# A change to a kernel

A Trainium2 kernel in raw Bass. Each change is traced through the code before it is run; then its result is given, and at the end why.

## The inputs

From the reference program:

~~~python
kernel_name = 'mk_decoder_preln_d2_seqx_r4_7f8960'
~~~

The reference program's inputs, by name, type and shape:

~~~text
x: float32 [16, 512, 256]
ctx_1024: float32 [16, 64, 256]
fside_BxSxS2_0: float32 [16, 512, 64]
mask_BxSxS2_bf1: bool [16, 512, 64]
mask_BxSxS2_ik1: int32 [16, 512, 64]
L0_attn_norm_w: float32 [256]
L0_attn_A_w: float32 [256, 256]
L0_attn_A_b: float32 [256]
L0_attn_B_w: float32 [256, 256]
L0_attn_C_w: float32 [256, 256]
L0_attn_D_w: float32 [256, 256]
L0_attn_out_w: float32 [256, 256]
L0_attn_out_b: float32 [256]
L0_xattn_Wq: float32 [256, 256]
L0_xattn_bq: float32 [256]
L0_xattn_Wk: float32 [256, 256]
L0_xattn_bk: float32 [256]
L0_xattn_Wv: float32 [256, 256]
L0_xattn_bv: float32 [256]
L0_xattn_Wo: float32 [256, 256]
L0_xattn_bo: float32 [256]
L0_ffn_W: float32 [256, 256]
L0_ffn_b: float32 [256]
L0_ffn_V_r: float32 [256, 32]
L0_ffn_C: float32 [256, 32]
L1_attn_W_ih: float32 [80, 256]
L1_attn_W_hh: float32 [80, 20]
L1_attn_b_ih: float32 [80]
L1_attn_b_hh: float32 [80]
L1_attn_W_mu: float32 [3, 20]
L1_attn_b_mu: float32 [3]
L1_attn_W_sig: float32 [1, 20]
L1_attn_b_sig: float32 [1]
L1_xattn_wq_k: float32 [256, 256]
L1_xattn_wq_b: float32 [256]
L1_xattn_wk_k: float32 [256, 256]
L1_xattn_wk_b: float32 [256]
L1_xattn_wv_k: float32 [256, 256]
L1_xattn_wv_b: float32 [256]
L1_xattn_wo_k: float32 [256, 256]
L1_xattn_wo_b: float32 [256]
L1_ffn_w_router: float32 [8, 256]
L1_ffn_w_fc: float32 [8, 128, 256]
L1_ffn_w_proj: float32 [8, 256, 128]
~~~

## The kernel

This version passes the check below. Parts that the changes do not touch are left out, as marked.

~~~python
from contextlib import ExitStack
import concourse.bass as bass
from concourse import mybir
ALU = mybir.AluOpType
ACT = mybir.ActivationFunctionType
F32 = mybir.dt.float32
BF16 = mybir.dt.bfloat16
I32 = mybir.dt.int32
AX_X = mybir.AxisListType.X
P = 128
B, S, D = 16, 512, 256
SK, H = 64, 16
GB = 4
NC_, NG = S // P, B // GB
NT = GB * P
NH = D // P
NP = H // 2
HD = D // H
PE_ = 20
NE = 8
STEPS = P // NG
EPS = 1e-5
FMAX = 3.3895313892515355e38
VW = 2 * HD + 2
LAYER0_UNITS = (12, 4)
T = NC_ * B * P
TILE_SLOTS, OUT_SLOTS = 10, 5
TILES = (40, 24, 16, 16)
FIRST_TILE = (0, 40, 64, 80, 96)
SETTLED = (2 * NG, 3 * NG, 3 * NG + 2, NC_ * NG)
STORED = (2 * B * P, 3 * B * P, (3 * B + B // 2) * P, T)
ROOM = (32, 16, 8, 8)
BASE = (0, 304, 464, 544)
ID_ROWS = 79872
def bodies(stage):
    return NG // 2 if stage < 2 or stage > NC_ else NG
def lane_unit(lane, stage, r):
    if stage < 2:
        return 0, stage, 2 * r + lane, 2 * stage + r, 2 * stage + r
    if stage == NC_ + 1:
        n = 3 * NG * lane + r
        return 1, NC_ - 1, 2 * r + 1 - lane, n, LAYER0_UNITS[lane] + n
    if lane == 0:
        return 0, stage, r, NG * (stage - 1) + r, NG * (stage - 1) + r
    return 1, stage - 2, r, NG * (stage - 2) + r, NG * (stage - 2) + LAYER0_UNITS[1] + r
def chunks_done(lane, c):
    return 2 * min(c + 1, 2) + (NG * max(c - 1, 0) if lane == 0 else 0)
def phase_of(q, c):
    return max(c - 1, 0) if c < NC_ - 1 else 2 + (q >= SETTLED[2])
def tiles_in(stage, r):
    phase = 0 if stage == NC_ else 3 if stage > NC_ + 1 else 1 + r
    return phase, TILES[phase] // (NG if phase == 0 else 1)
LANES = [[lane_unit(lane, stage, r) for stage in range(NC_ + 2) if lane or stage != NC_ for r in range(bodies(stage))]
         for lane in range(2)]
class LayerNorm:
    def __init__(self, lane, sb, sem):
        name, self.first = f"ln{lane}", LAYER0_UNITS[lane]
        self.stats, self.mv = sb(f"{name}_stats", [P, GB, 6]), sb(f"{name}_mv", [P, GB, 2])
        self.ve, self.rstd = sb(f"{name}_ve", [P, 2, GB]), sb(f"{name}_rstd", [P, 2, GB])
        self.tmp = sb(f"{name}_tmp", [P, 4, GB])
        self.shift = sb(f"{name}_shift", [P, GB])
        self.offset = sem(f"{name}_offset")
        self.small, self.inv = sem(f"{name}_small"), sem(f"{name}_inv")
        self.normed_act, self.normed_dve = sem(f"{name}_normed_act"), sem(f"{name}_normed_dve")
        self.turned, self.landed = sem(f"{name}_turned"), sem(f"{name}_landed")
    def before(self, layer, n, k):
        return 4 * n + k if layer == 0 else 4 * self.first + 2 * n + k - 4
    def before_small(self, layer, n, k):
        return 26 * n + (0, 11, 16, 21)[k] if layer == 0 else 26 * self.first + 10 * n + 5 * (k - 4)
    def before_roots(self, layer, n, k):
        return 5 * n + (0, 2, 3, 4)[k] if layer == 0 else 5 * self.first + 3 * n + k - 4
class Scan:
    def __init__(self, lane, sem):
        self.x_load, self.base_ready, self.p_ready = sem(f"x_load{lane}"), sem(f"base_ready{lane}"), sem(f"p_ready{lane}")
        self.t_act, self.u_ready = sem(f"t_act{lane}"), sem(f"u_ready{lane}")
        self.s_small = sem(f"s_small{lane}")
        self.g_ready, self.projected, self.x_ready = sem(f"g_ready{lane}"), sem(f"projected{lane}"), sem(f"x_ready{lane}")
        self.f_base = sem(f"f_base{lane}")
        self.xg_ready = sem(f"xg_ready{lane}")
        self.x3_store, self.xln_store = sem(f"x3_store{lane}"), sem(f"xln_store{lane}")
class Position:
    def __init__(self, lane, sb, sem):
        name = f"pos{lane}"
        self.x3_load, self.x5_store = sem(f"{name}_x3_load"), sem(f"{name}_x5_store")
        self.history = [sem(f"{name}_history{i}") for i in range(2)]
        self.acted, self.masked, self.turned = sem(f"{name}_acted"), sem(f"{name}_masked"), sem(f"{name}_turned")
        self.landed, self.context = sem(f"{name}_landed"), sem(f"{name}_context")
        self.root, self.x4 = sem(f"{name}_root"), sem(f"{name}_x4")
        self.squares, self.nrm = sb(f"{name}_squares", [P, GB]), sb(f"{name}_nrm", [P, 2, GB])
class Attention:
    def __init__(self, name, sem):
        self.turns, self.lands, self.kbd = sem(f"{name}_turns"), sem(f"{name}_lands"), sem(f"{name}_kbd")
        self.scores, self.top = sem(f"{name}_scores"), sem(f"{name}_top")
        self.exped, self.summed = sem(f"{name}_exped"), sem(f"{name}_summed")
        self.gated, self.turned, self.exT = sem(f"{name}_gated"), sem(f"{name}_turned"), sem(f"{name}_exT")
        self.pv, self.inv, self.o = sem(f"{name}_pv"), sem(f"{name}_inv"), sem(f"{name}_o")
        self.base, self.done, self.v_load = sem(f"{name}_base"), sem(f"{name}_done"), sem(f"{name}_v_load")
        self.m_load, self.neg = sem(f"{name}_m_load"), sem(f"{name}_neg")
class Tiles:
    def __init__(self, name, sb):
        self.xres, self.xnat = sb(f"{name}_xres", [P, GB, D]), sb(f"{name}_xnat", [P, GB, D])
        self.xT, self.qT = sb(f"{name}_xT", [P, NH, NT]), sb(f"{name}_qT", [P, NH, NT])
        self.kg = sb(f"{name}_kg", [P, NH, GB, SK])
        self.kbd = [sb(f"{name}_kbd{i}", [P, NH, NE, SK]) for i in range(2)]
        self.vg = sb(f"{name}_vg", [P, GB, NP * VW])
        self.scratch = sb(f"{name}_scratch", [P, 3 * NH * GB * (P + 1)])
        self.ex = [self.scratch[:, i * H * SK:(i + 1) * H * SK].rearrange("p (a k) -> p a k", a=H) for i in range(2)]
        self.exT = self.scratch[:, 2 * H * SK:3 * H * SK].rearrange("p (j a t) -> p j a t", j=2, a=4)
        self.mx, self.sums, self.rs = sb(f"{name}_mx", [P, 4, NE]), sb(f"{name}_sums", [P, 4, NE]), sb(f"{name}_rs", [P, 4, NE])
        self.neg = sb(f"{name}_neg", [P, GB, SK], BF16)
def positive(value):
    return not (isinstance(value, int) and value <= 0)
def norm_steps(k, after, rms=False):
    steps = [("dve", "stat", 2 * k + h, 1.2, after[h:h + 1]) for h in range(2)]
    steps += [("pool", "root", k, 1.0, [("stat", 2 * k + 1)])]
    if rms:
        steps += [("dve", "rms", 0, 1.2, [("root", k)]), ("pool", "root", 9, 1.0, [("rms", 0)])]
    steps += [("dve", "offset", k, 0.35 if rms else 0.2, [("root", 9 if rms else k)])]
    steps += [("act", "norm", 2 * k, 1.2, [("offset", k)]), ("dve", "norm", 2 * k + 1, 1.0, [("offset", k)])]
    steps += [("pe", "turn", 2 * k + h, 0.45, [("norm", 2 * k + h)]) for h in range(2)]
    steps += [("act", "land", 2 * k + h, 0.6, [("turn", 2 * k + 1)]) for h in range(2)]
    return steps
def attention_steps(l, k, one_bank=True):
    steps = [("pe", "query", h, 1.7, [("land", 2 * k + 1)]) for h in range(2)]
    steps += [("act", "qland", h, 0.7, [("query", h)]) for h in range(2)]
    steps += [("dve", "neg", 0, 0.3, [])]
    for u in range(2 * GB):
        steps += [
            ("pool", "keys", u, 1.07, [("score", u - 4)]),
            ("pe", "score", u, 1.1, [("qland", u % 2), ("keys", u), ("neg", 0), ("exp", 4 * (u - 2) + 3)]),
            ("dve", "max", u, 0.65, [("score", u), ("exp", 4 * (u - 4) + 3)])]
        steps += [("act", "exp", 4 * u + e, 0.45, [("max", u), ("pturn", u - 4)])
                  for e in range(4)]
        if l == 1:
            steps += [("dve", "sums", u, 0.88, [("exp", 4 * u + 3), ("o", u - 4)]), ("pool", "gate", u, 1.27, [("sums", u)])]
        steps += [
            ("pe", "pturn", u, 0.45, [("gate", u) if l else ("exp", 4 * u + 3), ("o" if one_bank else "pland", u - 1)]),
            ("act", "pland", u, 0.6, [("pturn", u), ("pv", u - 2)]),
            ("pe", "pv", u, 0.8, [("pland", u), ("o", u - 1)]),
            ("dve", "o", u, 0.2 if l else 0.45, [("pv", u)] + ([("sums", u)] if l else []))]
    steps += [("pool", "orow", 0, 2.3, [("keys", 7)])]
    steps += [("pe", "oturn", h, 0.45, [("o", 4 * h + 3), ("exp", 31)]) for h in range(2)]
    steps += [("act", "oland", h, 0.6, [("oturn", 1)]) for h in range(2)]
    steps += [("pe", "proj", h, 1.75, [("oland", 1)]) for h in range(2)]
    steps += [("dve", "add", h, 0.7, [("proj", h), ("orow", 0)]) for h in range(2)]
    return steps
def layer0_steps():
    steps = norm_steps(0, [], rms=True)
    steps += [("act", "base", 0, 2.4, [("rms", 0)]), ("pool", "brow", 0, 2.3, [("base", 0)]),
              ("sp", "loadx", 0, 0.1, [("base", 0), ("norm", 1)]), ("dve", "carryin", 0, 0.3, [])]
    before = [[], [], [], [("tanh", 0)], [("u", 0)], [("tanh", 1)], [("tanh", 2)], [("tanh", 3)]]
# ... lines 152 to 162 left out
    steps += norm_steps(2, [("add", 0), ("add", 1)])
# ... lines 164 to 170 left out
def row_steps():
    steps = [("pe", "rows", i, 1.3, []) for i in range(NG)]
    steps += [("dve", "rows", 5, 1.0, [("rows", 3)]), ("act", "rows", 4, 0.25, [("rows", 5)]), ("pe", "rows", 6, 0.4, [("rows", 4)]),
              ("act", "rows", 7, 0.3, [("rows", 6)]), ("dve", "rows", 8, 0.45, [("rows", 7)]), ("pe", "rows", 9, 0.3, [("rows", 8)]),
              ("dve", "rows", 10, 0.6, [("rows", 9), ("rows", 4)])]
    return steps
def layer1_steps(c, rows, one_bank, behind=None):
    steps = row_steps() if rows else []
    steps += [("sp", "loadx3", 0, 0.1, [])]
# ... lines 180 to 196 left out
    steps += norm_steps(5, [("add", 0), ("add", 1)])
# ... lines 198 to 203 left out
    steps = []
# ... lines 205 to 223 left out
def lstm_steps(count):
    steps = [("pool", "slots", k, 0.55, [("gates", 8 * k - 13)]) for k in range(count // 8)]
    for s in range(count):
        steps += [("pe", "gates", s, 0.34, [("state", s - 1), ("slots", s // 8)]), ("act", "tanh", s, 0.37, [("gates", s)]),
                  ("dve", "cell", s, 0.5, [("tanh", s)]), ("act", "tcell", s, 0.15, [("cell", s)]),
                  ("dve", "state", s, 0.17 if s % 8 < 7 else 0.6, [("tcell", s)])]
    return steps
HOPS = {"pe": 0.15, "act": 0.08, "dve": 0.08, "pool": 0.1, "sp": 0.2, "dma": 7.0, "clock": 0.0}
PACE = {0: (4.0, 0.4), 1: (16.0, 0.6), 2: (4.0, 0.3), 3: (0.0, 0.4), 4: (-18.0, 0.35), 5: (22.0, 0.4), 6: (0.0, 0.4)}
HALVED = ("product", "query", "out", "proj", "ffn", "gated", "base")
TILE_EVERY = (8.5, 4.5, 6.5, 0.5)
TILE_LAG = (0.5, 3.0, 8.0, 0.1)
IDLE, FILL, WARM = 0.3, 0.9, (0, 1, 2, 3, 4, 6)
def planned(stage, rows):
    spreads = range(72, 152, 8) if 1 <= stage <= NC_ else (0,)
    return min((planned_at(stage, rows, spread, window) for spread in spreads for window in (0.2, PACE[stage][1])), key=lambda plan: plan[0])[1]
# ... lines 240 to 252 left out
    steps, after, last = {}, {}, {}
    for stream, found in streams.items():
        for engine, family, index, takes, needs in found:
# ... lines 256 to 268 left out
        steps[key] = (engine, takes, needs)
# ... lines 270 to 273 left out
    def remaining(key):
        if key not in rest:
            rest[key] = steps[key][1] + HOPS[steps[key][0]] + max([remaining(x) for x in after.get(key, [])], default=0.0)
        return rest[key]
# ... lines 278 to 313 left out
PLANS = {(stage, rows): planned(stage, rows) for stage in range(NC_ + 3) for rows in (False, True)
         if 2 <= stage < NC_ + 2 or not rows}
def positions(lane, c, n):
    return sum(range(1, c + 1)) * NG + (c + 1) * (n - NG * c) if lane else NC_ * n
def histories(lane, i, c, n):
    even, odd = c // 2 + 1, (c + 1) // 2
    if lane == 0:
        return (even, odd)[i % 2] * n
    return (sum(k // 2 + 1 for k in range(c)) * NG + even * (n - NG * c), sum((k + 1) // 2 for k in range(c)) * NG + odd * (n - NG * c))[i % 2]
def unit_number(lane, c, g, n):
    return NG * c + g if c == NC_ - 1 else n
def settled_before(lane, c, g, n):
    if c < NC_ - 1:
        return n
    return (0 if g == 1 else 14) if lane == 0 else (12 if g == 0 else 13)
def run_stages(engine, name, step, lstm_step, expert_step, totals):
    def body(stage, r, rows=False):
        for who, stream, family, index in PLANS[stage, rows]:
            if who == name and stream == 2:
# ... lines 333 to 349 left out
        body(stage, 0, rows=True)
# ... lines 351 to 358 left out
def decoder_program(nc, a, out):
    ctx = ExitStack()
    with ctx:
        def sb(name, shape, dt=F32):
            return ctx.enter_context(nc.sbuf_tensor(name, shape, dt))
        def ps(name, shape, dt=F32):
            return ctx.enter_context(nc.psum_tensor(name, shape, dt))
        def sem(name):
            return ctx.enter_context(nc.semaphore(name))
        x3_dram = nc.dram_tensor("x3_dram", [B, S, D], F32, kind="Internal").ap()
        xln_dram = nc.dram_tensor("xln_dram", [B, S, D], F32, kind="Internal").ap()
        k_dram = nc.dram_tensor("k_dram", [2, P, NH, B, SK], F32, kind="Internal").ap()
        v_dram = nc.dram_tensor("v_dram", [2, B, P, NP * VW], F32, kind="Internal").ap()
        id_dram = nc.dram_tensor("id_dram", [ID_ROWS, 2], I32, kind="Internal").ap()
        x5_dram = nc.dram_tensor("x5_dram", [NC_, B, P, 2 * D], F32, kind="Internal").ap()
        ident = sb("ident", [P, P])
        tri = sb("tri", [P, P])
        same = sb("same", [P, P], BF16)
        headmask = sb("headmask", [P, NE])
        rank = sb("rank", [P, NE])
        neghalf = sb("neghalf", [P, GB])
        ones_row = sb("ones_row", [1, NE])
        held = sb("held", [1, 1 + TILE_SLOTS + OUT_SLOTS])
        before = sb("before", [P, P], BF16)
        every = sb("every", [P, P], BF16)
# ... lines 384 to 399 left out
        wR = sb("wR", [P, NH, NE])
        normw = sb("normw", [P, NH])
        biasA = sb("biasA", [P, NH])
        biasQ = [sb(f"biasQ{l}", [P, NH]) for l in range(2)]
        biasK = [sb(f"biasK{l}", [P, NH]) for l in range(2)]
        biasG = sb("biasG", [96, 2])
        rowOut = sb("rowOut", [P, D])
        rowO = [sb(f"rowO{l}", [P, D]) for l in range(2)]
        rowF = sb("rowF", [P, D])
        ones = sb("ones", [P, 1])
        warm = sb("warm", [P, NT], BF16)
        R = sb("R", [P, B, 3 * P])
        slots = sb("slots", [P, STEPS + 2, B])
        gates = sb("gates", [96, B])
        uin = sb("uin", [64, B])
        carry = sb("carry", [P, NH, B])
        tiles = [Tiles(f"l{l}", sb) for l in range(2)]
# ... lines 417 to 425 left out
        tD = [sb(f"tD{lane}", [P, NT])[:, :] for lane in range(2)]
# ... lines 427 to 439 left out
        tile_f, tile_i = sb("tile_f", [1, 2, TILES[0]]), sb("tile_i", [1, 2, TILES[0]], I32)
        steps_row = sb("steps_row", [1, 2, 64])
        whole = lambda w: w[:, :, :].rearrange("p h n -> p (h n)")
        xw = [whole(w) for w in (wA, wB, wC, wD, wOut, wF, wQ[0], wO[0])]
        parts = lambda w: [w[:, i:i + 2 * D] for i in range(0, 4 * D, 2 * D)]
        xw += parts(xin[0].rearrange("p b d -> p (b d)"))
        xg = tD + [sb(f"xg{i}", [P, 2 * D])[:, :] for i in range(2, TILE_SLOTS)]
        xid = [sb(f"xid{i}", [P, 2], I32) for i in range(TILE_SLOTS)]
        xgT = [sb(f"xgT{i}", [P, D]) for i in range(2)]
        xh = [sb(f"xh{i}", [P, P]) for i in range(2)]
        xq = [sb(f"xq{i}", [P, P]) for i in range(2)]
        xy = [sb(f"xy{i}", [P, D]) for i in range(OUT_SLOTS)]
        ctxA = xln[1][:, :, :, :].rearrange("p i b d -> p (i b d)").rearrange("p (h b k) -> p h b k", h=NH, b=B)
        kv_w = [(tiles[l].xres[:, 0:NH, :], tiles[l].xres[:, NH:2 * NH, :]) for l in range(2)]
        once = tiles[0].xnat
        nobody = tiles[1].xnat[:, :, :].rearrange("p b d -> p (b d)")[:, 0:ID_ROWS // P].bitcast(I32)
        tok32 = tiles[1].xnat[:, 3, 0:2 * NC_ * B].rearrange("p (c b k) -> p c b k", c=NC_, b=B)
        before_p = tiles[1].xnat[:, 3, P:P + 1]
        posl = tiles[1].xT[0:64, 0, :].rearrange("p (c t) -> p c t", c=NC_)
        jrow = tiles[1].qT[0:1, :, :]
        KT = [tiles[l].scratch[:, 0:NH * B * SK].rearrange("p (h b k) -> p h b k", h=NH, b=B) for l in range(2)]
# ... lines 461 to 496 left out
            sem(n) for n in ("m_take", "m_turned", "m_landed", "m_hidden", "m_leaked", "m_acted", "m_expert", "m_added", "m_give"))
        o_store = [sem(f"o_store{i}") for i in range(OUT_SLOTS)]
        halves = lambda w: w.rearrange("(h p) n -> p h n", p=P)
        unit = lambda t, c, g: t[bass.ds(GB * g, GB), c * P:(c + 1) * P, :].rearrange("b t d -> t b d")
        NLOAD = 0
        loads = [
            (ident[:, :], a["c_ident"]), (tri[:, :], a["c_tri"]), (headmask[:, :], a["c_headmask"]),
            (rank[:, :], a["c_rank"]), (posl, a["c_posl"]),
            (jrow, a["c_jrow"]),
            (wA[:, :, :], halves(a["A_w"])), (wB[:, :, :], halves(a["B_w"])), (wC[:, :, :], halves(a["C_w"])),
            (wD[:, :, :], halves(a["D_w"])), (wOut[:, :, :], halves(a["out_w"])),
            (wQ[0][:, :, :], halves(a["Wq"])), (wQ[1][:, :, :], halves(a["wq_k"])),
            (wO[0][:, :, :], halves(a["Wo"])), (wO[1][:, :, :], halves(a["wo_k"])),
# ... lines 510 to 533 left out
        NLOAD = 16 * (len(loads) + len(late_loads))
        block = ctx.enter_context(nc.Block())
        @block.sync
        def _(sp):
# ... lines 538 to 545 left out
            for l in range(2):
                sp.dma_start(k_dram[l], KT[l]).then_inc(k_store, 16)
            for l in range(2):
                for b in range(B):
# ... lines 550 to 556 left out
            def load_x(lane, c, g, n):
                l0 = scans[lane]
                if n:
                    sp.wait_ge(l0.base_ready, n)
                    sp.wait_ge(ln[lane].normed_act, ln[lane].before(0, n, 0) - 3)
                    sp.wait_ge(ln[lane].normed_dve, ln[lane].before(0, n, 0) - 3)
                sp.dma_start(xin[lane], unit(a["x"], c, g)).then_inc(l0.x_load, 16)
            def load_context(lane, layer, c, g, m):
                t, w = at[lane], tiles[lane]
                if m:
                    sp.wait_ge(t.kbd, 2 * GB * m)
                    sp.wait_ge(t.pv, 2 * GB * m)
                    sp.wait_ge(t.neg, m)
                    if layer == 1 and m > LAYER0_UNITS[lane]:
                        sp.wait_ge(t.gated, 2 * GB * (m - LAYER0_UNITS[lane]))
                sp.dma_start(w.vg[:, :, :], v_dram[layer, bass.ds(GB * g, GB), :, :].rearrange("b p n -> p b n")
                             ).then_inc(t.v_load, 16)
                sp.dma_start(w.kg[:, :, :, :], k_dram[layer, :, :, bass.ds(GB * g, GB), :]).then_inc(t.m_load, 16)
                if layer == 0:
                    sp.dma_start(mask8[lane][:, :, :], unit(a["mask0"], c, g)).then_inc(t.m_load, 16)
                else:
                    sp.dma_start(mask32[lane][:, :, :], unit(a["mask1"], c, g)).then_inc(t.m_load, 16)
                    sp.dma_start(gp[lane][:, :, :], unit(a["fside"], c, g)).then_inc(t.m_load, 16)
            def load_history(lane, i, c, g, n):
                used = positions(lane, c, n) + (i - 1 if i >= 2 else 0)
                for k in range(2):
                    sp.wait_ge(scans[k].xln_store, 16 * chunks_done(k, i))
                if lane == 1 and n == 0:
                    sp.wait_ge(scans[1].base_ready, LAYER0_UNITS[1])
                    sp.wait_ge(ln[1].normed_act, ln[1].before(1, 0, 4))
                    sp.wait_ge(ln[1].normed_dve, ln[1].before(1, 0, 4))
                if positive(used):
                    sp.wait_ge(po[lane].context, used)
                sp.dma_start(xln[lane][:, i % 2, :, :], unit(xln_dram, i, g)).then_inc(po[lane].history[i % 2], 16)
            def sp_step(lane, layer, family, index, c, g, n, m):
# ... lines 592 to 598 left out
                elif family == "store":
                    sp.wait_ge(ln[lane].normed_act, ln[lane].before(1, n, 5) + 1)
                    sp.wait_ge(ln[lane].normed_dve, ln[lane].before(1, n, 5) + 1)
                    sp.dma_start(x5_dram[c, bass.ds(GB * g, GB), :, 0:D].rearrange("b t d -> t b d"), tiles[lane].xres[:, :, :]).then_inc(po[lane].x5_store, 16)
                    sp.dma_start(x5_dram[c, bass.ds(GB * g, GB), :, D:2 * D].rearrange("b t d -> t b d"), tiles[lane].xnat[:, :, :]).then_inc(po[lane].x5_store, 16)
                elif family == "loadx3":
                    if positive(n):
                        sp.wait_ge(po[lane].x5_store, 32 * n)
                    for k in range(2):
                        sp.wait_ge(scans[k].x3_store, 16 * (LAYER0_UNITS[k] if k else chunks_done(k, c)))
                    sp.dma_start(tiles[lane].xres[:, :, :], unit(x3_dram, c, g)).then_inc(po[lane].x3_load, 16)
                elif family == "history" and index < NC_:
# ... lines 611 to 623 left out
            def load_experts(first):
                for q in (first, first + 1):
                    s = q % TILE_SLOTS
                    if q >= TILE_SLOTS:
                        sp.wait_ge(m_expert, q - TILE_SLOTS + 1)
                        sp.wait_ge(o_store[(q - TILE_SLOTS) % OUT_SLOTS], 16 * ((q - TILE_SLOTS) // OUT_SLOTS + 1))
                    j = q - max(x for x in FIRST_TILE if x <= q)
                    which = sp.value_load(tile_i[0:1, 0, j:j + 1], min_val=0, max_val=NE - 1)
                    start = sp.value_load(tile_i[0:1, 1, j:j + 1], min_val=0, max_val=ID_ROWS - P)
                    sp.dma_start(xid[s][:, :], id_dram[bass.ds(start, P), :]).then_inc(m_in[s // 2], 16)
                    sp.dma_start(xw[s][:, 0:D].rearrange("p (h n) -> p h n", h=NH), halves(a["w_fc"])[:, :, bass.ds(which * P, P)]
                                 ).then_inc(m_in[s // 2], 16)
                    sp.dma_start(xw[s][:, D:2 * D], a["w_proj"][:, bass.ds(which, 1), :].rearrange("p o n -> p (o n)")).then_inc(m_in[s // 2], 16)
            for stage in range(NC_ + 3):
                for r in range(bodies(stage) if stage < NC_ + 2 else 1):
# ... lines 639 to 655 left out
        def _(pe):
# ... lines 657 to 660 left out
            pe.matmul(banks[0][1], tri[0:1, :], posl[0:1, :, :].rearrange("p c t -> p (c t)"), start=True, stop=True)
            pe.transpose(banks[0][2][:, 0:P], tri[:, :], ident[:, :]).then_inc(prep_pe, 1)
            n = 0
            for l in range(2):
# ... lines 665 to 686 left out
            def turn(l, h, src, done):
                for m in range(NH):
                    for b in (2 * h, 2 * h + 1):
                        i = pe.transpose(banks[l][m][:, b * P:(b + 1) * P], src[:, b, m * P:(m + 1) * P], ident[:, :])
                i.then_inc(done, 1)
            def project(l, b, x, w, done):
                for k in range(NH):
                    i = pe.matmul(pairs[l][:, b * D:(b + 1) * D], x[:, k, b * P:(b + 1) * P], w[:, k, :],
                                  start=(k == 0), stop=(k == NH - 1))
                if b % 2:
                    i.then_inc(done, 1)
            def attention_step(l, layer, family, i_, c, n, m):
                t, w = at[l], tiles[l]
                if family == "query":
# ... lines 701 to 705 left out
                    if k:
                        i.then_inc(t.turns, 1)
                    return
                if family == "oturn":
# ... lines 710 to 714 left out
                if family == "proj":
                    pe.wait_ge(t.lands, 4 * m + 4)
                    project(l, i_, w.xT, wO[layer], t.turns)
                    return
                u, (b, j), N = i_, divmod(i_, 2), 2 * GB * m + i_
                if family == "score":
                    if u < 2:
                        pe.wait_ge(t.lands, 4 * m + u + 1)
                    else:
                        pe.wait_ge(t.exped, N - 1)
                    if u == 0:
                        pe.wait_ge(t.neg, m + 1)
                    pe.matmul(banks[l][j], same[:, :], w.neg[:, b:b + 1, :].broadcast_to([P, NE, SK]), start=True, stop=False)
                    pe.wait_ge(t.kbd, N + 1)
                    pe.matmul(banks[l][j], w.qT[:, j, b * P:(b + 1) * P],
                              w.kbd[b % 2][:, j, :, :].rearrange("p a k -> p (a k)"), start=False, stop=True
                              ).then_inc(t.scores, 1)
                elif family == "pturn":
                    if layer == 0:
                        pe.wait_ge(t.exped, N + 1)
                    else:
                        pe.wait_ge(t.gated, 2 * GB * n + i_ + 1)
# ... lines 737 to 755 left out
            def pe_lstm(family, s, c, time, k, pieces):
                if s % 8 == 0:
                    pe.wait_ge(l_in, pieces + s // 8 + 1)
                pe.wait_ge(l_t, k + s + 1)
                pe.matmul(pg[:, 0:B], wcat[:, :], slots[:, s % STEPS, :], start=True, stop=True).then_inc(l_pe, 1)
            def pe_step(lane, layer, family, i_, c, g, n, m):
                l0 = scans[lane]
# ... lines 763 to 863 left out
            def pe_totals(phase):
                pe.wait_ge(counts_done, SETTLED[phase] + phase)
                if phase >= 2:
                    pe.wait_ge(m_added, FIRST_TILE[phase])
                pe.matmul(total_row, every[:, :], counts[:, :], start=True, stop=True).then_inc(rank_pe, 1)
                if phase == 2:
                    pe.wait_ge(table_small, 11 * phase + 1)
# ... lines 871 to 900 left out
        def _(act):
# ... lines 902 to 912 left out
            def act_lstm(family, s, c, time, k, pieces):
                if family == "tanh":
                    act.wait_ge(l_pe, k + s + 1)
                    act.activation(gates[:, :], pg[0:96, 0:B], ACT.Tanh).then_inc(l_tanh, 1)
                    act.activation(gate_in, pg[96:96 + PE_, 0:B], ACT.Tanh).then_inc(l_tanh, 1)
                else:
                    act.wait_ge(l_c, k + s + 1)
                    act.activation(tcell, cell, ACT.Tanh, scale=0.5).then_inc(l_tc, 1)
            def act_step(lane, layer, family, i_, c, g, n, m):
# ... lines 922 to 1000 left out
                elif family == "square":
# ... lines 1002 to 1006 left out
                    act.activation(wexp[lane][:, i_ * width:(i_ + 1) * width], irow[:, 0:width], ACT.Square,
                                   bias=posb[:, bass.ds(GB * g + i_, 1)], scale=posa[:, bass.ds(GB * g + i_, 1)]).then_inc(p.acted, 1)
                elif family == "weight":
                    p = po[lane]
# ... lines 1011 to 1014 left out
                elif family == "squares":
                    p = po[lane]
                    width = (c + 1) * P
                    if i_ == 0:
# ... lines 1019 to 1021 left out
                        else:
                            act.wait_ge(l0.xln_store, 16 * LAYER0_UNITS[lane])
                    else:
                        act.wait_ge(p.acted, 12 * n + 8 + i_)
# ... lines 1026 to 1038 left out
            def act_expert(family, phase, q, k, r):
                if family == "mland":
                    act.wait_ge(m_turned, q + 1)
                    if positive(q - 1):
                        act.wait_ge(m_hidden, q - 1)
                    act.activation(xgT[k % 2][:, :], x_turn(phase), ACT.Identity).then_inc(m_landed, 1)
                elif family == "mrelu":
                    act.wait_ge(m_hidden, q + 1)
                    act.activation(xh[k % 2][:, :], x_hidden(phase), ACT.Relu).then_inc(m_acted, 1)
                else:
                    act.wait_ge(m_leaked, q + 1)
                    if positive(q - 1):
                        act.wait_ge(m_expert, q - 1)
                    act.activation(xq[k % 2][:, :], xh[k % 2][:, :], ACT.Square, scale=0.5).then_inc(m_acted, 1)
            run_stages(act, "act", act_step, act_lstm, act_expert, lambda phase: None)
        @block.vector
        def _(dve):
# ... lines 1056 to 1059 left out
            dve.memset(ones_row[:, :], 1.0)
            dve.memset(ones[:, :], 1.0)
            dve.memset(every[:, :], 1.0)
            dve.memset(counts[:, :], 0.0)
            dve.memset(nobody, T)
            dve.memset(warm[:, :], 1.0)
            dve.memset(carry[:, :, :], 0.0)
            for t in xg[2:]:
                dve.memset(t, 0.0)
            dve.memset(slots[:, :, :], 0.0)
            dve.memset(R[64:128, :, :], 0.0)
            dve.memset(vg[:, :, :], 0.0).then_inc(prep_in, 1)
            dve.wait_ge(prep_in, 2)
            for b in range(GB):
# ... lines 1074 to 1096 left out
            dve.tensor_tensor(wF[:, :, :], banks[0][0][:, 0:NH * D].rearrange("p (h n) -> p h n", h=NH), wF[:, :, :],
                              ALU.add).then_inc(prep_in, 1)
            dve.tensor_reduce(before_p, tri[:, :], AX_X, ALU.add).then_inc(prep_in, 1)
            dve.wait_ge(prep_in, 5)
            for c in range(NC_):
# ... lines 1102 to 1107 left out
            dve.tensor_copy(below[:, :], banks[0][2][:, 0:P])
            dve.tensor_scalar(tok32[:, 0, 0, :], before_p.broadcast_to([P, 2]), -1.0, float(P), ALU.mult, ALU.add).then_inc(prep_in, 1)
            made = 7
            for axis, size in ((0, NC_), (1, B)):
# ... lines 1112 to 1141 left out
            def statistics(s, h, small, src):
                for b in (2 * h, 2 * h + 1):
                    i = dve.bn_stats(s.stats[:, b, :], src[:, b, :])
                i.then_inc(s.small, 1)
                dve.wait_ge(s.small, small + 2 * h + 1)
                dve.memset(s.tmp[:, 0, h:h + 1], 0.0)
                for b in (2 * h, 2 * h + 1):
                    i = dve.bn_aggr(s.mv[:, b, :], s.stats[:, b, :])
                i.then_inc(s.small, 1)
                if h:
                    dve.wait_ge(s.small, small + 4)
                    dve.tensor_scalar(s.ve[:, 0, :], s.mv[:, :, 1], EPS, None, ALU.add).then_inc(s.small, 1)
            def rms(s, small, roots):
                dve.wait_ge(s.inv, roots + 1)
                dve.tensor_tensor(s.tmp[:, 0, :], s.rstd[:, 0, :], s.rstd[:, 0, :], ALU.mult).then_inc(s.small, 1)
                dve.wait_ge(s.small, small + 6)
                dve.tensor_tensor(s.tmp[:, 1, :], s.tmp[:, 0, :], s.mv[:, :, 1], ALU.mult).then_inc(s.small, 1)
                dve.wait_ge(s.small, small + 7)
                dve.tensor_scalar(s.ve[:, 1, :], s.tmp[:, 1, :], EPS, None, ALU.add).then_inc(s.small, 1)
                dve.scalar_tensor_tensor(s.tmp[:, 2, :], s.mv[:, :, 0], -1.0, s.rstd[:, 0, :], ALU.mult, ALU.mult).then_inc(s.small, 1)
                dve.tensor_scalar(s.tmp[:, 0, :], s.rstd[:, 0, :], 1.0, None, ALU.add).then_inc(s.small, 1)
            def offset(s, scale):
                dve.scalar_tensor_tensor(s.shift[:, :], s.mv[:, :, 0], -1.0, scale, ALU.mult, ALU.mult).then_inc(s.offset, 1)
            def add_product(l, h, done):
                x = tiles[l].xres[:, 2 * h:2 * h + 2, :]
                dve.tensor_tensor(x, banks[l][h].rearrange("p (b d) -> p b d", b=2), x, ALU.add).then_inc(done, 1)
            def attention_step(l, layer, family, i_, c, n, m):
                t, w = at[l], tiles[l]
                u, (b, j), N = i_, divmod(i_, 2), 2 * GB * m + i_
                heads = slice(NE * j, NE * j + NE)
                if family == "neg":
                    if layer == 0:
                        dve.wait_ge(t.m_load, 32 * n + 32)
                        dve.tensor_scalar(w.neg[:, :, :], mask8[l][:, :, :], 1.0, -FMAX, ALU.subtract, ALU.mult).then_inc(t.neg, 1)
                    else:
                        dve.wait_ge(t.m_load, 32 * LAYER0_UNITS[l] + 48 * n + 48)
                        dve.tensor_scalar(w.neg[:, :, :], mask32[l][:, :, :], 1.0, -1e9, ALU.subtract, ALU.mult).then_inc(t.neg, 1)
                elif family == "max":
                    if u >= 4:
                        dve.wait_ge(t.exped, N - 3)
                    dve.wait_ge(t.scores, N + 1)
                    dve.tensor_reduce(w.mx[:, u % 4, :], banks[l][j].rearrange("p (a k) -> p a k", a=NE), AX_X, ALU.min).then_inc(t.top, 1)
                elif family == "sums":
# ... lines 1185 to 1190 left out
                elif family == "o":
# ... lines 1192 to 1194 left out
                    if layer == 0:
                        dve.reciprocal(rs, o[:, :, 2 * HD:VW]).then_inc(t.inv, 1)
                    dve.wait_ge(t.inv, N + 1)
                    dve.tensor_tensor(
# ... lines 1199 to 1202 left out
                elif family == "add":
                    dve.wait_ge(t.turns, 6 * m + i_ + 5)
                    if i_ == 0:
                        dve.wait_ge(t.base, m + 1)
# ... lines 1207 to 1376 left out
            def dve_expert(family, phase, q, k, r):
                written = q // OUT_SLOTS if isinstance(q, int) else 2 * r + k // OUT_SLOTS
                if family == "mleaky":
                    dve.wait_ge(m_acted, 2 * q + 1)
                    dve.tensor_tensor(xh[k % 2][:, :], x_hidden(phase), xh[k % 2][:, :], ALU.add).then_inc(m_leaked, 1)
                    return
                dve.wait_ge(m_expert, q + 1)
                if positive(q - OUT_SLOTS + 1):
                    dve.wait_ge(m_give, q - OUT_SLOTS + 1)
                    dve.wait_ge(o_store[k % OUT_SLOTS], 16 * written)
                dve.tensor_tensor(xy[k % OUT_SLOTS][:, :], x_out(phase), xg[k % TILE_SLOTS][:, 0:D], ALU.add).then_inc(m_added, 1)
# ... lines 1388 to 1432 left out
        def _(pool):
            pool.wait_ge(prep_done, 1)
            def add_row(l, row, done):
                w = tiles[l]
                pool.tensor_tensor(w.xres[:, :, :], w.xres[:, :, :],
                                   row[:, :].rearrange("p (o d) -> p o d", o=1).broadcast_to([P, GB, D]),
                                   ALU.add).then_inc(done, 1)
            def pool_lstm(family, i_, c, time, k, pieces):
                if i_ == 0:
                    for lane in range(2):
                        pool.wait_ge(scans[lane].xg_ready, chunks_done(lane, c))
                if positive(k - 24 + 8 * i_):
                    pool.wait_ge(l_pe, k - 24 + 8 * i_)
                at_ = 8 * (i_ % (STEPS // 8))
                pool.tensor_copy(slots[0:96, at_:at_ + 8, :],
                                 R[0:96, :, bass.ds((c % 3) * P + time + 8 * i_, 8)].rearrange("p b t -> p t b")
                                 ).then_inc(l_in, 1)
            def pool_step(lane, layer, family, i_, c, g, n, m):
                t, w, l0, s = at[lane], tiles[lane], scans[lane], ln[lane]
                b, j = divmod(i_, 2)
                N = 2 * GB * m + i_
# ... lines 1454 to 1468 left out
                    add_row(lane, rowOut, l0.f_base)
                elif family == "frow":
                    pool.wait_ge(s.normed_act, s.before(0, n, 3))
                    pool.wait_ge(s.normed_dve, s.before(0, n, 3))
                    add_row(lane, rowF, l0.f_base)
                elif family == "orow":
                    add_row(lane, rowO[layer], t.base)
                elif family == "keys":
                    if i_ == 0:
                        pool.wait_ge(t.m_load, 32 * n + 32 if layer == 0 else 32 * LAYER0_UNITS[lane] + 48 * n + 48)
                    if positive(N - 3):
                        pool.wait_ge(t.scores, N - 3)
                    pool.tensor_tensor(
                        w.kbd[b % 2][:, j, :, :], w.kg[:, j, b:b + 1, :].broadcast_to([P, NE, SK]),
                        headmask[:, :].rearrange("p (a o) -> p a o", o=1).broadcast_to([P, NE, SK]), ALU.mult
                    ).then_inc(t.kbd, 1)
                elif family == "gate":
                    ex = w.ex[b % 2][:, NE * j:NE * j + NE, :]
                    pool.wait_ge(t.summed, 2 * GB * n + i_ + 1)
                    pool.tensor_tensor(ex, ex, gp[lane][:, b:b + 1, :].broadcast_to([P, NE, SK]), ALU.mult).then_inc(t.gated, 1)
                elif family == "ids":
                    q = unit_number(lane, c, g, n)
# ... lines 1491 to 1505 left out
            def pool_expert(family, phase, q, k, r):
                s = k % TILE_SLOTS
                turns = q // TILE_SLOTS if isinstance(q, int) else r
                if family == "mgather":
                    if positive(q - TILE_SLOTS + 1):
                        pool.wait_ge(m_added, q - TILE_SLOTS + 1)
                    pool.wait_ge(m_in[s // 2], 96 * turns + 96)
                    pool.tensor_tensor(held[:, 1 + s:2 + s], neghalf[0:1, 0:1], neghalf[0:1, 1:2], ALU.mult).then_inc(m_take, 1)
                    stored = STORED[phase]
                    pool.indirect_dma_start(xg[s][:, :], None, rows5[0:stored], bass.IndirectOffsetOnAxis(ap=xid[s][:, 0:1], axis=0),
                                            bounds_check=stored - 1, oob_is_err=False).then_inc(m_rows[s // 2], 16)
                else:
                    pool.wait_ge(m_added, q + 1)
                    pool.tensor_tensor(held[:, 1 + TILE_SLOTS + k % OUT_SLOTS:2 + TILE_SLOTS + k % OUT_SLOTS], neghalf[0:1, 0:1], neghalf[0:1, 1:2], ALU.mult).then_inc(m_give, 1)
                    pool.indirect_dma_start(rows6, bass.IndirectOffsetOnAxis(ap=xid[s][:, 1:2], axis=0), xy[k % OUT_SLOTS][:, :], None,
                                            bounds_check=T - 1, oob_is_err=False).then_inc(o_store[k % OUT_SLOTS], 16)
            run_stages(pool, "pool", pool_step, pool_lstm, pool_expert, lambda phase: None)
def _constants():
# ... lines 1524 to 1534 left out
    return {
        "c_ident": np.eye(P, dtype=np.float32), "c_tri": (p[:, None] <= p[None, :]).astype(np.float32),
        "c_headmask": (p[:, None] // HD == np.arange(NE)[None, :]).astype(np.float32),
        "c_rank": np.tile(np.arange(NE, 0, -1, dtype=np.float32), (P, 1)),
# ... lines 1539 to 1541 left out
def kernel(**inputs):
# ... lines 1543 to 1574 left out
    for name, v in data.items():
        v = _np.ascontiguousarray(v)
        arrays[f"in_{name}"] = v
        args[name] = nc.dram_tensor(f"in_{name}", v.shape, _mybir.dt.from_np(v.dtype), kind="ExternalInput").ap()
    out = nc.dram_tensor("out_0", (B, S, D), F32, kind="ExternalOutput").ap()
# ... lines 1580 to 1583 left out
~~~

## The check

Each version is built for the chip and then run in the instruction-level simulator with its race detector on. The run must end, and the outputs must be finite and agree with the reference within bounds. A version can fail by a data race, a semaphore race, a deadlock, NaN or inf, wrong values, a read of memory that it has not written, or a refusal by the build. The simulator fills memory that was never written with NaN and refuses most reads of bytes that still belong to an earlier tile.

## Change 1, to the kernel above

~~~diff
--- before.py
+++ after.py
@@ -24,6 +24,7 @@
 VW = 2 * HD + 2
 LAYER0_UNITS = (12, 4)
 T = NC_ * B * P
+LOADS = (16 * (NE * NH + 1), 16 * (NE * NH + 2))
 TILE_SLOTS, OUT_SLOTS = 10, 5
 TILES = (40, 24, 16, 16)
 FIRST_TILE = (0, 40, 64, 80, 96)
@@ -89,7 +90,7 @@
         self.squares, self.nrm = sb(f"{name}_squares", [P, GB]), sb(f"{name}_nrm", [P, 2, GB])
 class Attention:
     def __init__(self, name, sem):
-        self.turns, self.lands, self.kbd = sem(f"{name}_turns"), sem(f"{name}_lands"), sem(f"{name}_kbd")
+        self.turns, self.lands = sem(f"{name}_turns"), sem(f"{name}_lands")
         self.scores, self.top = sem(f"{name}_scores"), sem(f"{name}_top")
         self.exped, self.summed = sem(f"{name}_exped"), sem(f"{name}_summed")
         self.gated, self.turned, self.exT = sem(f"{name}_gated"), sem(f"{name}_turned"), sem(f"{name}_exT")
@@ -100,8 +101,7 @@
     def __init__(self, name, sb):
         self.xres, self.xnat = sb(f"{name}_xres", [P, GB, D]), sb(f"{name}_xnat", [P, GB, D])
         self.xT, self.qT = sb(f"{name}_xT", [P, NH, NT]), sb(f"{name}_qT", [P, NH, NT])
-        self.kg = sb(f"{name}_kg", [P, NH, GB, SK])
-        self.kbd = [sb(f"{name}_kbd{i}", [P, NH, NE, SK]) for i in range(2)]
+        self.kbd = sb(f"{name}_kbd", [P, GB, NH, NE, SK])
         self.vg = sb(f"{name}_vg", [P, GB, NP * VW])
         self.scratch = sb(f"{name}_scratch", [P, 3 * NH * GB * (P + 1)])
         self.ex = [self.scratch[:, i * H * SK:(i + 1) * H * SK].rearrange("p (a k) -> p a k", a=H) for i in range(2)]
@@ -126,8 +126,7 @@
     steps += [("dve", "neg", 0, 0.3, [])]
     for u in range(2 * GB):
         steps += [
-            ("pool", "keys", u, 1.07, [("score", u - 4)]),
-            ("pe", "score", u, 1.1, [("qland", u % 2), ("keys", u), ("neg", 0), ("exp", 4 * (u - 2) + 3)]),
+            ("pe", "score", u, 1.1, [("qland", u % 2), ("neg", 0), ("exp", 4 * (u - 2) + 3)]),
             ("dve", "max", u, 0.65, [("score", u), ("exp", 4 * (u - 4) + 3)])]
         steps += [("act", "exp", 4 * u + e, 0.45, [("max", u), ("pturn", u - 4)])
                   for e in range(4)]
@@ -138,7 +137,7 @@
             ("act", "pland", u, 0.6, [("pturn", u), ("pv", u - 2)]),
             ("pe", "pv", u, 0.8, [("pland", u), ("o", u - 1)]),
             ("dve", "o", u, 0.2 if l else 0.45, [("pv", u)] + ([("sums", u)] if l else []))]
-    steps += [("pool", "orow", 0, 2.3, [("keys", 7)])]
+    steps += [("pool", "orow", 0, 2.3, [("score", 3)])]
     steps += [("pe", "oturn", h, 0.45, [("o", 4 * h + 3), ("exp", 31)]) for h in range(2)]
     steps += [("act", "oland", h, 0.6, [("oturn", 1)]) for h in range(2)]
     steps += [("pe", "proj", h, 1.75, [("oland", 1)]) for h in range(2)]
@@ -374,7 +373,6 @@
         ident = sb("ident", [P, P])
         tri = sb("tri", [P, P])
         same = sb("same", [P, P], BF16)
-        headmask = sb("headmask", [P, NE])
         rank = sb("rank", [P, NE])
         neghalf = sb("neghalf", [P, GB])
         ones_row = sb("ones_row", [1, NE])
@@ -403,9 +401,9 @@
         biasQ = [sb(f"biasQ{l}", [P, NH]) for l in range(2)]
         biasK = [sb(f"biasK{l}", [P, NH]) for l in range(2)]
         biasG = sb("biasG", [96, 2])
-        rowOut = sb("rowOut", [P, D])
+        rows0 = sb("rows0", [P, 2, D])
+        rowOut, rowF = rows0[:, 0, :], rows0[:, 1, :]
         rowO = [sb(f"rowO{l}", [P, D]) for l in range(2)]
-        rowF = sb("rowF", [P, D])
         ones = sb("ones", [P, 1])
         warm = sb("warm", [P, NT], BF16)
         R = sb("R", [P, B, 3 * P])
@@ -443,12 +441,12 @@
         xw = [whole(w) for w in (wA, wB, wC, wD, wOut, wF, wQ[0], wO[0])]
         parts = lambda w: [w[:, i:i + 2 * D] for i in range(0, 4 * D, 2 * D)]
         xw += parts(xin[0].rearrange("p b d -> p (b d)"))
-        xg = tD + [sb(f"xg{i}", [P, 2 * D])[:, :] for i in range(2, TILE_SLOTS)]
+        xg = tD + [rows0[:, :, :].rearrange("p i d -> p (i d)")] + [sb(f"xg{i}", [P, 2 * D])[:, :] for i in range(3, TILE_SLOTS)]
         xid = [sb(f"xid{i}", [P, 2], I32) for i in range(TILE_SLOTS)]
-        xgT = [sb(f"xgT{i}", [P, D]) for i in range(2)]
-        xh = [sb(f"xh{i}", [P, P]) for i in range(2)]
-        xq = [sb(f"xq{i}", [P, P]) for i in range(2)]
-        xy = [sb(f"xy{i}", [P, D]) for i in range(OUT_SLOTS)]
+        xgT = [R[:, OUT_SLOTS + i, P:3 * P] for i in range(2)]
+        xh = [R[:, 8, (1 + i) * P:(2 + i) * P] for i in range(2)]
+        xq = [R[:, 9, (1 + i) * P:(2 + i) * P] for i in range(2)]
+        xy = [R[:, i, P:3 * P] for i in range(OUT_SLOTS)]
         ctxA = xln[1][:, :, :, :].rearrange("p i b d -> p (i b d)").rearrange("p (h b k) -> p h b k", h=NH, b=B)
         kv_w = [(tiles[l].xres[:, 0:NH, :], tiles[l].xres[:, NH:2 * NH, :]) for l in range(2)]
         once = tiles[0].xnat
@@ -500,7 +498,7 @@
         unit = lambda t, c, g: t[bass.ds(GB * g, GB), c * P:(c + 1) * P, :].rearrange("b t d -> t b d")
         NLOAD = 0
         loads = [
-            (ident[:, :], a["c_ident"]), (tri[:, :], a["c_tri"]), (headmask[:, :], a["c_headmask"]),
+            (ident[:, :], a["c_ident"]), (tri[:, :], a["c_tri"]),
             (rank[:, :], a["c_rank"]), (posl, a["c_posl"]),
             (jrow, a["c_jrow"]),
             (wA[:, :, :], halves(a["A_w"])), (wB[:, :, :], halves(a["B_w"])), (wC[:, :, :], halves(a["C_w"])),
@@ -564,14 +562,17 @@
             def load_context(lane, layer, c, g, m):
                 t, w = at[lane], tiles[lane]
                 if m:
-                    sp.wait_ge(t.kbd, 2 * GB * m)
+                    sp.wait_ge(t.scores, 2 * GB * m)
                     sp.wait_ge(t.pv, 2 * GB * m)
                     sp.wait_ge(t.neg, m)
                     if layer == 1 and m > LAYER0_UNITS[lane]:
                         sp.wait_ge(t.gated, 2 * GB * (m - LAYER0_UNITS[lane]))
                 sp.dma_start(w.vg[:, :, :], v_dram[layer, bass.ds(GB * g, GB), :, :].rearrange("b p n -> p b n")
                              ).then_inc(t.v_load, 16)
-                sp.dma_start(w.kg[:, :, :, :], k_dram[layer, :, :, bass.ds(GB * g, GB), :]).then_inc(t.m_load, 16)
+                for e in range(NE):
+                    rows = slice(HD * e, HD * e + HD)
+                    for h in range(NH):
+                        sp.dma_start(w.kbd[rows, :, h, e, :], k_dram[layer, rows, h, bass.ds(GB * g, GB), :]).then_inc(t.m_load, 16)
                 if layer == 0:
                     sp.dma_start(mask8[lane][:, :, :], unit(a["mask0"], c, g)).then_inc(t.m_load, 16)
                 else:
@@ -725,9 +726,10 @@
                     if u == 0:
                         pe.wait_ge(t.neg, m + 1)
                     pe.matmul(banks[l][j], same[:, :], w.neg[:, b:b + 1, :].broadcast_to([P, NE, SK]), start=True, stop=False)
-                    pe.wait_ge(t.kbd, N + 1)
+                    if u == 0:
+                        pe.wait_ge(t.m_load, LOADS[0] * n + LOADS[0] if layer == 0 else LOADS[0] * LAYER0_UNITS[l] + LOADS[1] * n + LOADS[1])
                     pe.matmul(banks[l][j], w.qT[:, j, b * P:(b + 1) * P],
-                              w.kbd[b % 2][:, j, :, :].rearrange("p a k -> p (a k)"), start=False, stop=True
+                              w.kbd[:, b, j, :, :].rearrange("p a k -> p (a k)"), start=False, stop=True
                               ).then_inc(t.scores, 1)
                 elif family == "pturn":
                     if layer == 0:
@@ -1063,8 +1065,10 @@
             dve.memset(counts[:, :], 0.0)
             dve.memset(nobody, T)
             dve.memset(warm[:, :], 1.0)
+            for t in tiles:
+                dve.memset(t.kbd[:, :, :, :, :], 0.0)
             dve.memset(carry[:, :, :], 0.0)
-            for t in xg[2:]:
+            for t in xg[3:]:
                 dve.memset(t, 0.0)
             dve.memset(slots[:, :, :], 0.0)
             dve.memset(R[64:128, :, :], 0.0)
@@ -1171,10 +1175,10 @@
                 heads = slice(NE * j, NE * j + NE)
                 if family == "neg":
                     if layer == 0:
-                        dve.wait_ge(t.m_load, 32 * n + 32)
+                        dve.wait_ge(t.m_load, LOADS[0] * n + LOADS[0])
                         dve.tensor_scalar(w.neg[:, :, :], mask8[l][:, :, :], 1.0, -FMAX, ALU.subtract, ALU.mult).then_inc(t.neg, 1)
                     else:
-                        dve.wait_ge(t.m_load, 32 * LAYER0_UNITS[l] + 48 * n + 48)
+                        dve.wait_ge(t.m_load, LOADS[0] * LAYER0_UNITS[l] + LOADS[1] * n + LOADS[1])
                         dve.tensor_scalar(w.neg[:, :, :], mask32[l][:, :, :], 1.0, -1e9, ALU.subtract, ALU.mult).then_inc(t.neg, 1)
                 elif family == "max":
                     if u >= 4:
@@ -1473,15 +1477,6 @@
                     add_row(lane, rowF, l0.f_base)
                 elif family == "orow":
                     add_row(lane, rowO[layer], t.base)
-                elif family == "keys":
-                    if i_ == 0:
-                        pool.wait_ge(t.m_load, 32 * n + 32 if layer == 0 else 32 * LAYER0_UNITS[lane] + 48 * n + 48)
-                    if positive(N - 3):
-                        pool.wait_ge(t.scores, N - 3)
-                    pool.tensor_tensor(
-                        w.kbd[b % 2][:, j, :, :], w.kg[:, j, b:b + 1, :].broadcast_to([P, NE, SK]),
-                        headmask[:, :].rearrange("p (a o) -> p a o", o=1).broadcast_to([P, NE, SK]), ALU.mult
-                    ).then_inc(t.kbd, 1)
                 elif family == "gate":
                     ex = w.ex[b % 2][:, NE * j:NE * j + NE, :]
                     pool.wait_ge(t.summed, 2 * GB * n + i_ + 1)
~~~

### Trace

1. Hunks in order.
- `LOADS` constant: 16*(8*2+1)=272 and 16*(8*2+2)=288.
- `Attention`: semaphore `kbd` removed.
- `Tiles`: `kg` and the two `kbd` buffers become one `kbd` [P, 4, 2, 8, 64].
- `attention_steps`: the pool "keys" steps and the score's need of them go; "orow" now needs `("score", 3)` in the plan.
- `headmask` buffer and its load removed.
- `rowOut`, `rowF` become views of `rows0`.
- `xg[2]` aliases `rows0`; `xgT`, `xh`, `xq`, `xy` alias `R`.
- `load_context`: waits `t.scores` for `t.kbd`; 16 key DMAs straight into `kbd`.
- PE score: waits `t.m_load` at u == 0 in place of `t.kbd`.
- DVE: memset of both `kbd` to 0; the `xg` memset starts at 3.
- DVE neg: new `m_load` counts.
- Pool: "keys" branch deleted with its waits on `m_load` and `scores`.

2. Do the load counts match? Layer 0: 8*2 key DMAs plus `mask0` = 17, 17*16 = 272. Layer 1: 16 plus `mask1` plus `fside` = 18, 288. Lane 0, layer 0, n=0 waits for 272, n=1 for 544, n=11 for 3264; layer 1, n=0 waits for 12*272+288 = 3552. Several DMAs share one semaphore, but each wait is for the full total, and the next unit's loads wait for `t.scores` 8*m, which the PE reaches only after passing the m_load wait at u == 0. The counts close.

3. Is the block-diagonal content the same? The old product used `p // HD == e` with HD=16. The new DMA for e writes partitions 16e..16e+15, all GB, half h, column block e: destination [16, 4, 64], source [16, 4, 64]. For e=0 these are partitions 0-15, for e=7 partitions 112-127. All other elements keep the memset zero, since no other printed line writes `kbd`. The values agree.

4. Does the memset come before the first key DMA? The memset precedes the `vg` memset that increments `prep_in`, and `v_dram` is filled from work that follows the `vg` memset. The exact SP waits are in left-out lines. The printed order gives no sign of a gap, so nothing is held against it.

5. Is `kbd` overwritten while scores read it? SP waits `t.scores >= 8*m`, incremented by the completion of the matmul that reads it. For m=1 that is all eight scores. That closes the WAR. The matmul operand `w.kbd[:, b, j, :, :]` is 512 contiguous fp32, one PSUM bank of output, which is legal.

6. Space: each `kbd` is 16384 bytes against 2048+8192 = 10240 before, so +12288 for two. Saved: headmask 32, one `xg` 2048, `xgT` 2048, `xh` 1024, `xq` 1024, `xy` 5120 = 11296. Net growth is 992 bytes; the total cannot be formed from the printed lines.

7. The `R` aliases: `xy`, `xgT`, `xh`, `xq` lie in columns P:3P, batches 0-9. LSTM chunk c reads `(c % 3) * P`, so chunk 3 reads 0:P and chunks 1, 2 read P:3P. Experts begin in stage 4 by `tiles_in`; chunk 3 is the chunk then remaining, by the printed stage arithmetic. The column ranges are disjoint. Chunk 2's pool reads feed `l_in`, then PE, ACT and DVE before their stage 4 work, as far as the printed lines show.

8. `xg[2]` over `rows0`: `rowF` is read in "frow", whose waits use `before(0, n, 3)`, layer 0 only. Lane 0 has no unit at stage 4, and its layer 0 work ends at stage 3. Skipped out-of-bounds rows keep finite bias values. No conflict appears from the printed lines.

9. Which waits left with the pool "keys" block? `pool.wait_ge(t.m_load, ...)` and `pool.wait_ge(t.scores, N - 3)`. Two pool users stood behind them: "gate" and "orow".
Gate reads `gp`, loaded under `m_load`. It waits `t.summed`, which follows exp, max and score, and the PE passed the m_load total at u == 0. Gate closes.

10. Orow: `elif family == "orow": add_row(lane, rowO[layer], t.base)`. `add_row` does `pool.tensor_tensor(w.xres, w.xres, row, ADD)` with no wait. It reads and writes `tiles[lane].xres` in place. Does anything else order it after the layer norm that reads `xres`? The neighbour "frow" first waits `s.normed_act` and `s.normed_dve`, which shows that this add must follow both engines' norm work. Orow has neither.

11. In the old code, keys 7 for unit m waited for `t.scores >= 8*m + 7 - 3 = 8*m+4`, so scores 0 to 3 had completed. Score 0 waits on `t.lands` (4*m+1), the query landing after the query, after the turns of `xnat`, after the norms on ACT and DVE. Thus keys 7 proved that both norms had read `xres`, and orow inherited that from the pool's own order.

12. New code, layer 0, lane 0, first unit (m=0, stage 0). The lane's pool steps before orow are the norm's "root", which is placed after the statistics and before the offset. Layer 0 has no gate. After root, the norm's `("act", "norm", 2k)` and `("dve", "norm", 2k+1)` run on ACT and DVE after the offset. Orow follows root on the pool with no wait on `normed_act`, `normed_dve`, `scores` or `lands`.

13. Does the plan entry `("score", 3)` hold it back? It is a need used to place steps in `PLANS`; engines then run their own lists, and `steps` emits no semaphore wait by itself: every wait stands in the step functions, as `("keys", 7)` in the old plan did. The plan fixes only the pool's issue order relative to other pool steps. Other pool work of stage 0 belongs to the other lane, with that lane's semaphores. The Trainium skill's architecture page says the engines are independent and synchronize only through semaphores, and that unsynced access to the same memory is a real hazard. Lines 1454 to 1468 are left out, but the orow branch is printed whole and carries no wait.

14. Does layer 1 suffer too? There gate 7 is listed before orow and waits `t.summed` for its unit, hence scores and norms are behind it. Layer 1 closes; layer 0, from the first unit on, does not. The later reader, "add", waits `t.base`, so only the start side is open.

15. Forecast. Counts, contents and aliases hold as far as printed. The deleted wait on `t.scores` was the only order between the norm's reads of `xres` and the pool's in-place add in layer 0. The pool can add `rowO` while ACT and DVE still normalise `xres`; even if timing spares the values, nothing orders the accesses, and the race detector should report it in the first units.

Verdict before the run: it fails with a data race (chance of passing: 6 in 100).

### Result

The version failed with a data race.

~~~text
RaceCondition: Single-core race (core 0)
WRITE(l1_xres) without proper synchronization with prior op READ(l1_xres) which is Activation instruction #37, but this WRITE is only synchronized with Activation instructions through #36.
Prior Instruction I-13410 : ACT Activation wait:S[ln1_offset]>=2 out=[dt.float32@l1_xnat_set:[[1024, 128], [1, 256]]] in=[dt.float32@l1_xres_set:[[1024, 128], [1, 256]], dt.float32@ln1_shift_set:[[4, 128], [1, 1]], dt.float32@ln1_rstd_set:[[8, 128], [1, 1]], 0] func=ActivationFunctionType.Identity 
Current Instruction I-28405 :  PL TensorTensor out=[dt.float32@l1_xres_set:[[1024, 128], [1, 1024]]] in=[dt.float32@l1_xres_set:[[1024, 128], [1, 1024]], dt.float32@rowO0_set:[[256, 128], [0, 4], [1, 256]]] op=AluOpType.add  update:S[at1_base]++1
~~~

## Trying a fix

Step 12 found this fault, here in lane 1: ACT #37, waiting on `ln1_offset` >= 2, reads `l1_xres`, while the pool's add of `rowO0` is ordered only through #36. `orow` must wait for four scores of its unit, in both layers, replacing the count `keys` 7 supplied.

~~~diff
--- before.py
+++ after.py
@@ -1477,4 +1477,5 @@
                     add_row(lane, rowF, l0.f_base)
                 elif family == "orow":
+                    pool.wait_ge(t.scores, N + 4)
                     add_row(lane, rowO[layer], t.base)
                 elif family == "gate":
~~~

For `orow`, `i_` is 0, so `N + 4` is 8m + 4, the old count at `keys` 7. Scores follow the landings and both norms, so the add follows their reads. The plan already places `orow` after `("score", 3)`, which makes a deadlock unlikely, and no space is added. The remaining risk is a second race in the aliases of `R` and `rows0`, or in the key loads, whose early waits are partly left out. Chance of passing: 77 in 100.

The patched version passed the check.

The run confirms that the wait closes the reported race and that no other fault stopped the check; the patched version was not run on a chip. The patch cures the fault and keeps the whole change. "must wait for four scores" is too strong: score 0 alone already follows both norms by step 11, so `N + 4` restores the old threshold but is more than the norms' reads need. That both norms precede the scores rests partly on left-out lines.

## Why change 1 failed

The deciding rule comes from the message and the Trainium skill's architecture overview: engines are independent and synchronize only through semaphores, and unsynced access to the same memory is a real hazard. Before the change, the wait in `keys` 7 stood ahead of `orow` in the Pool queue. The change deleted that wait, and `orow` has none of its own, so a chip could normalise values already holding `rowO`. Corruption on a chip was not run.

The trace in hindsight. The forecast of the trace was right, and steps 9 to 13 decided it: the deleted Pool wait, its threshold, and the plan need that emits no wait. The message names the other lane than step 12 followed; the code path is the same.

Step 12: "The lane's pool steps before orow are the norm's "root"" omits the printed `("pool", "brow", 0, ...)`, which does not order the second norm's reads. Step 13 is false where it gives the other pool work of stage 0 to the other lane alone: `brow` and `frow` of the same lane are pool work of that stage too, but neither orders this add after its unit's second norm.

Steps 4, 7 and 8 rested partly on left-out lines, step 11 on the hidden query and turn waits, and step 14 on the planner's order. The patched version keeps the aliases, zeroing and counts and passes, so the doubts of steps 4, 7, 8 and 11 are settled for the simulator.

Step 14 is not settled: `orow` needs only `("score", 3)` in the plan, and the planner lines that would show whether being listed after gate 7 fixes the issue order are left out. The patched version waits in both layers, so it no longer depends on that order.

To carry over. When a block is deleted from an in-order engine's queue, list its semaphore waits and check each later step on that engine, above all in-place writes that have no wait of their own. A dependency in a scheduling plan orders nothing across engines unless a step function emits the wait.
